# A change to a kernel

A Trainium2 kernel in raw Bass. Each change is traced through the code before it is run; then its result is given, and at the end why.

## The inputs

From the reference program:

~~~python
kernel_name = 'mk_gps_d1_gnn_r8_2e20fa'
~~~

The reference program's inputs, by name, type and shape:

~~~text
x: float32 [12500, 256]
src: int32 [212500]
dst: int32 [212500]
edge_weight: float32 [212500]
L0_gnn_W1: float32 [256, 256]
L0_gnn_b1: float32 [256]
L0_gnn_W2: float32 [256, 256]
L0_gnn_b2: float32 [256]
L0_gnn_eps: float32 [1]
L0_mix_w_qkv: float32 [768, 256, 5]
L0_mix_bn_gamma: float32 [768]
L0_mix_bn_beta: float32 [768]
L0_mix_w_dw: float32 [768, 1, 5]
L0_mix_w_pw: float32 [768, 32, 1]
L0_mix_w_res: float32 [256, 512, 1]
L0_mix_b_res: float32 [256]
L0_ffn_attention_mask: float32 [8, 1, 1, 512]
L0_ffn_wr: float32 [256, 1]
L0_ffn_br: float32 [1]
L0_ffn_w1: float32 [256, 1024]
L0_ffn_b1: float32 [1024]
L0_ffn_w2: float32 [1024, 256]
L0_ffn_b2: float32 [256]
~~~

## The kernel

This version passes the check below. Parts that the changes do not touch are left out, as marked.

~~~python
from contextlib import ExitStack
import numpy as np
import concourse.bass as bass
from concourse import mybir
ALU = mybir.AluOpType
# ... lines 6 to 11 stand in the diff
C = 2
QC = 6
# ... lines 14 to 20 stand in the diff
BALL = float(np.float32(1.0 - 1e-5))
AMAX = float(np.arctanh(np.float64(np.float32(1.0 - 1e-5))))
ATT_EPS = 1e-15
BIG = 1.0e6
LOWEST = -3.0e38
class Link:
    def __init__(self, eng, sem, per, i):
        self.eng, self.sem, self.per, self.n, self.i = eng, sem, per, 0, i
# ... lines 29 to 32 left out
    def close(self):
        assert self.n == self.per, (self.n, self.per)
def build(nc, a, out):
    x, src, dst, ew = a["x"], a["src"], a["dst"], a["edge_weight"]
    N, E = x.shape[0], src.shape[0]
    NT = -(-N // P)
    NS = NT // 2
    LAST = N - (NT - 1) * P
    ET = -(-E // P)
    EC = -(-ET // P)
    FULL, TAIL = E // P, E % P
    SLOTS = -(-E // (NT * P)) + 1
    STEP_SLOTS = 2 * SLOTS
    TURNS = STEP_SLOTS // RING
    TW = EC * P + SLOTS + 1
# ... lines 48 to 50 left out
    assert NT % (2 * G) == 0 and STEP_SLOTS % RING == 0 and TAIL
    with ExitStack() as ctx:
        def sb(name, shape, dt=F32):
            return ctx.enter_context(nc.sbuf_tensor(name, shape, dt))
        def psum(name, shape, dt=F32):
            return ctx.enter_context(nc.psum_tensor(name, shape, dt))
        def sem(name):
            return ctx.enter_context(nc.semaphore(name))
# ... lines 59 to 64 left out
        resident = sb("resident", [P, C * NT * P])
        h0T = resident[:, :].rearrange("p (c n) -> p c n", c=C)
        srcT = sb("srcT", [P, TW])
        dstT = sb("dstT", [P, TW])
        ewT = sb("ewT", [P, TW])
        msg = [sb(f"msg{s}", [P, D]) for s in range(RING)]
        sel = [sb(f"sel{s}", [P, P]) for s in range(RING)]
        src_stage = [sb(f"src_stage{h}", [P, SLOTS + 1], I32) for h in range(2)]
        rem_msg = sb("rem_msg", [P, D])
        rem_sel = sb("rem_sel", [P, P])
        rem_src = sb("rem_src", [P, 1], I32)
        bounds = sb("bounds", [1, 4 * NT], I32)
        ident = sb("ident", [P, P])
        zeros = sb("zeros", [P, P])
        ones = sb("ones", [P, P])
        below = sb("below", [P, P])
        iota = sb("iota", [P, P])
        tile_col = sb("tile_col", [P, NT])
        iota_t = [sb(f"iota_t{h}", [P, P]) for h in range(2)]
        wqkvT = sb("wqkvT", [P, C, QC * P])
        mixW = sb("mixW", [P, QC, P])
        wresT = sb("wresT", [P, 4, D])
        w1T = sb("w1T", [P, C, D])
        w2T = sb("w2T", [P, C, D])
        b2_row = sb("b2_row", [P, D])
        bres_row = sb("bres_row", [P, D])
        wr_row = sb("wr_row", [P, D])
        cols = sb("cols", [P, 64])
        b1_col, br_col, eps_col, eps1_col = cols[:, 0:2], cols[:, 2:3], cols[:, 3:4], cols[:, 4:5]
        gam, bet, wdw = cols[:, 8:14], cols[:, 14:20], cols[:, 20:26]
        bn_a, bn_b = cols[:, 26:32], cols[:, 32:38]
# ... lines 96 to 102 stand in the diff
                n *= s
            v = base[:, at:at + n]
            if len(shape) == 2:
                v = v.rearrange("p (a b) -> p a b", b=shape[1])
            if len(shape) == 3:
                v = v.rearrange("p (a b c) -> p a b c", b=shape[1], c=shape[2])
            return v
        banks = [psum(f"bank{b}", [P, 512]) for b in range(5)]
        qkv = psum("qkv", [P, 3, 2, 2, P])
# ... lines 112 to 153 left out
        def params_act(act):
            def load(dst_ap, src_ap):
                act.dma_start(dst_ap, src_ap).then_inc(params_landed, 16)
            load(wqkvT[:, :, :], a["wqkvT"][2].rearrange("(c p) o -> p c o", p=P))
# ... lines 158 to 160 left out
            load(wresT[:, :, :], a["wresT"].rearrange("(c p) o -> p c o", p=P))
            load(w1T[:, :, :], a["W1T"].rearrange("(c p) o -> p c o", p=P))
            load(w2T[:, :, :], a["W2T"].rearrange("(c p) o -> p c o", p=P))
            load(b2_row[:, :], a["b2"].partition_broadcast(P))
            load(bres_row[:, :], a["b_res"].partition_broadcast(P))
            load(wr_row[:, :], a["wr"].partition_broadcast(P))
            load(b1_col, a["b1"])
# ... lines 168 to 173 left out
        def tables_pool(pool):
# ... lines 175 to 186 left out
            g.affine_select(out=ident[:, :], in_=zeros[:, :], compare_op=ALU.not_equal, fill=1.0, base=0,
# ... lines 188 to 195 left out
        def tables_vector(dve):
# ... lines 197 to 203 left out
            v.memset(att_eps_col, ATT_EPS)
            v.memset(tiny_col, TINY)
# ... lines 206 to 209 left out
            v.tensor_reduce(ends[:, 0, :], rows[:, 1], AX_X, ALU.max)
            v.tensor_reduce(ends[:, 1, :], rows[:, 1], AX_X, ALU.min).then_inc(ends_ready, 1)
# ... lines 212 to 222 left out
            v.tensor_reduce(lohi[:NT, 0:1], tmp_m[:NT], AX_X, ALU.min)
# ... lines 224 to 227 left out
            v.tensor_scalar(lohi_i[:NT, 1:2], lohi[:NT, 0:1], float(ET), float(SLOTS), ALU.min, ALU.add)
            link(v.tensor_reduce(lohi[:NT, 2:3], tmp_m[:NT], AX_X, ALU.max))
            v.tensor_scalar(lohi_i[:NT, 2:3], lohi[:NT, 0:1], float(ET), float(SLOTS + 1), ALU.min, ALU.add)
            v.tensor_copy(lohi_i[:NT, 3:4], lohi[:NT, 2:3]).then_inc(bounds_ready, 1)
            link.close()
        def tables_tensor(pe):
            pe.wait_ge(consts_ready, N_CONST)
            pe.wait_ge(ends_ready, 1)
            for k in range(2):
                nc.tensor.transpose(banks[k][0:EC, 0:P], ends[:, k, :], ident[:, :]).then_inc(ends_turned, 1)
            for k in range(3 * EC):
# ... lines 239 to 242 left out
                nc.tensor.transpose(banks[k % 3][:, 0:P], rows[:, k // EC, k % EC, :], ident[:, :]
# ... lines 244 to 247 left out
        xb = [view(work, 1792 * h, G, D) for h in range(2)]
        hb = [view(work, 3584 + 1792 * h, G, D) for h in range(2)]
        st = [view(work, 7168 + 200 * h, 200) for h in range(2)]
# ... lines 251 to 258 left out
        qkv_flat = qkv[:, :, :, :, :].rearrange("p a b c d -> p a (b c d)")
# ... lines 260 to 306 left out
        def norm_vector(dve, stats_turn):
            v = nc.vector
            def step(g, h, landed):
# ... lines 310 to 317 left out
                if isinstance(g, int):
# ... lines 319 to 325 left out
                v.tensor_scalar(var[:, 1], mv[:, :, 1], TINY, None, ALU.add).then_inc(var_ready, 1)
# ... lines 327 to 338 left out
                link(v.reciprocal(den, den))
# ... lines 340 to 342 left out
                link.close()
# ... lines 344 to 351 left out
        def norm_scalar(act):
# ... lines 353 to 355 left out
            def step(g, h, used):
# ... lines 357 to 359 left out
                link(nc.scalar.activation(t, var, ACT.Ln))
                nc.scalar.activation(y, t, ACT.Exp, scale=-0.5).then_inc(rsqrt_seed, 1)
                link.close()
                act.wait_ge(ln_in, g + 1)
                nc.scalar.activation(ln, num, ACT.Ln).then_inc(ln_out, 1)
                act.wait_ge(s0_ready, g + 1)
                if used is not None:
                    act.wait_ge(gram_used, used)
                for k in range(G):
                    nc.scalar.activation(hb[h][:, k], xb[h][:, k], ACT.Copy, scale=s0[:, k:k + 1]
                                         ).then_inc(h0_ready, 1)
                for k in range(G):
                    counted(act, h0_turned, turned)
                    for c in range(C):
                        ins = nc.scalar.activation(h0T[:, c, bass.ds((g * G + k) * P, P)],
                                                   turn_bank[k][:, c * P:(c + 1) * P],
                                                   ACT.Copy, accum_out=h0_sums[:, c, bass.ds(g * G + k, 1)])
# ... lines 377 to 382 left out
        def norm_tensor(pe):
# ... lines 384 to 386 left out
            def step(g, h, first):
                for k in range(G):
# ... lines 389 to 391 left out
                    for c in range(C):
                        ins = nc.tensor.transpose(turn_bank[k][:, c * P:(c + 1) * P], hb[h][:, k, c * P:(c + 1) * P],
                                                  ident[:, :])
                    ins.then_inc(h0_turned, 1)
                    for c in range(C):
# ... lines 397 to 406 left out
        gsb = view(work, 0, C, D)
        gw = view(work, 512, C, QC * P)
        bn_t = view(work, 2048 + 64, 64)
# ... lines 410 to 413 left out
        def bn_scalar(act):
            link = Link(act, act_bn_link, 1, 0)
            act.wait_ge(bn_var_ready, 1)
            link(nc.scalar.activation(bn_t[:, 40:46], bn_t[:, 16:22], ACT.Ln))
            nc.scalar.activation(bn_y, bn_t[:, 40:46], ACT.Exp, scale=-0.5).then_inc(bn_seed, 1)
        act_bn_link = sem("act_bn_link")
        gw_banks = [[banks[0][:, :], banks[1][:, 0:D]], [banks[2][:, :], banks[3][:, 0:D]]]
        def bn_vector(dve):
# ... lines 422 to 428 left out
            link(v.tensor_reduce(mean, h0_sums[:, :, :], AX_X, ALU.add))
            v.tensor_scalar(mean, mean, 1.0 / N, None, ALU.mult)
            dve.wait_ge(gram_done, 1)
            v.tensor_scalar(gsb[:, :, :], gram.rearrange("p (c d) -> p c d", c=C), 1.0 / N, None, ALU.mult
                            ).then_inc(gram_read, 1)
            dve.wait_ge(params_landed, 16 * n_params)
            for q in range(QC):
# ... lines 436 to 438 left out
            for c in range(C):
                v.tensor_tensor(gw[:, c, 0:512], gw_banks[c][0], wqkvT[:, c, 0:512], ALU.mult)
                ins = v.tensor_tensor(gw[:, c, 512:768], gw_banks[c][1], wqkvT[:, c, 512:768], ALU.mult)
            ins.then_inc(gw_read, 1)
            dve.wait_ge(stat_done, 1)
            link(v.tensor_copy(hm, banks[4][:, 8:8 + QC]))
            link(v.tensor_tensor(t1, hm, hm, ALU.mult))
            link(v.tensor_tensor(t1, banks[4][:, 0:QC], t1, ALU.subtract))
# ... lines 447 to 450 left out
            link(v.tensor_tensor(bn_a, bn_y, gam, ALU.mult))
            link(v.tensor_tensor(t2, hm, bn_a, ALU.mult))
            v.tensor_tensor(bn_b, bet, t2, ALU.subtract).then_inc(bn_ready, 1)
            link.close()
        def bn_tensor(pe):
# ... lines 456 to 458 left out
            for c in range(C):
                for part, (o, n) in enumerate(((0, 512), (512, 256))):
                    for b in range(C):
                        ins = nc.tensor.matmul(gw_banks[c][part], gsb[:, b, c * P:(c + 1) * P], wqkvT[:, b, o:o + n],
                                               start=(b == 0), stop=(b == C - 1))
            ins.then_inc(gw_done, 1)
            pe.wait_ge(gw_read, 1)
            for q in range(QC):
                for c in range(C):
                    nc.tensor.matmul(banks[4][:, q:q + 1], gw[:, c, q * P:(q + 1) * P], ones[:, 0:1],
                                     start=(c == 0), stop=(c == C - 1))
                for c in range(C):
                    ins = nc.tensor.matmul(banks[4][:, 8 + q:9 + q], wqkvT[:, c, q * P:(q + 1) * P],
                                           bn_t[:, c:c + 1], start=(c == 0), stop=(c == C - 1))
            ins.then_inc(stat_done, 1)
        xin = [view(work, D * h, D) for h in range(2)]
        xnin = [view(work, 512 + D * h, D) for h in range(2)]
# ... lines 476 to 482 stand in the diff
        sup = [view(work, 5632 + D * h, D) for h in range(2)]
        supT = view(work, 6144, C, 2 * P)
        gT = view(work, 6656, C, 2 * P)
# ... lines 486 to 494 stand in the diff
        s_col = [m[:, 4:5] for m in mix_s]
        c_col = [m[:, 5:6] for m in mix_s]
        s_y = [m[:, 6:8] for m in mix_s]
        s_t = [m[:, 8:10] for m in mix_s]
        n3_y = [m[:, 10:11] for m in mix_s]
        n3_t = [m[:, 11:12] for m in mix_s]
        pair_s = view(work, 9344, 64)
        n4sq, n4_y, n4_t, n4, e4, f4 = (pair_s[:, 2 * q:2 * q + 2] for q in range(6))
# ... lines 503 to 506 left out
        sumk = [m[:, 16:32] for m in mix_s]
# ... lines 508 to 511 left out
        iota_ready = sem("iota_ready")
        h1_done, h2_ready, s2_done, nsq_ready, s_ready = (
            sem("h1_done"), sem("h2_ready"), sem("s2_done"), sem("nsq_ready"), sem("s_ready"))
        vs_ready, v_read, om_ready, n3_ready = sem("vs_ready"), sem("v_read"), sem("om_ready"), sem("n3_ready")
# ... lines 516 to 522 stand in the diff
        out_ready = sem("out_ready")
        xin_landed = [sem(f"xin_landed{h}") for h in range(2)]
        xnin_landed = [sem(f"xnin_landed{h}") for h in range(2)]
# ... lines 526 to 531 stand in the diff
        def row_range(t, first, n):
            return t[bass.ds(first, n), :] if not isinstance(first, int) else t[first:first + n, :]
        def remainder(eng, t, first, body):
            lo = eng.value_load(bounds[0:1, bass.ds(t * 4 + 1, 1)], min_val=0, max_val=ET + SLOTS)
            hi = eng.value_load(bounds[0:1, bass.ds(t * 4 + 3, 1)], min_val=0, max_val=ET)
            with eng.If(lo < hi):
                first(lo)
                lo1 = eng.value_load(bounds[0:1, bass.ds(t * 4 + 2, 1)], min_val=0, max_val=ET + SLOTS + 1)
# ... lines 540 to 542 left out
        def main_sync(sp):
            def load_xn(i, h):
                after(sp, sup_ready, i * 2 + (h - 1))
                sp.dma_start(xnin[h], row_range(xn_dram, i * (2 * P) + h * P, P)).then_inc(xnin_landed[h], 16)
            def load_x(j, h, n=P):
                after(sp, out_ready, j * 2)
                sp.dma_start(xin[h][:n], row_range(x, j * (2 * P) + h * P, n)).then_inc(xin_landed[h], 16)
# ... lines 550 to 571 left out
        def main_pool(pool):
# ... lines 573 to 577 left out
            stage = pool.alloc_register("stage_p")
            pool.reg_mov(stage, 1)
# ... lines 580 to 586 left out
            def rem_first(h):
                def first(m):
                    counted(pool, rem_used, rem)
                    nc.gpsimd.indirect_dma_start(
                        out=rem_msg[:, :], out_offset=None, in_=xn_dram[:, :],
                        in_offset=bass.IndirectOffsetOnAxis(ap=src_stage[h][:, SLOTS:SLOTS + 1], axis=0)
                    ).then_inc(rem_landed, 16)
                return first
            with pool.Fori(0, NS) as i:
                for h in range(2):
                    counted(pool, staged, stage)
                    for k in range(SLOTS):
                        q = (h * SLOTS + k) % RING
# ... lines 600 to 602 left out
                            in_offset=bass.IndirectOffsetOnAxis(ap=src_stage[h][:, k:k + 1], axis=0)
                        ).then_inc(msg_landed[q], 16)
                    remainder(pool, i * 2 + h, rem_first(h), rem_body)
        def main_scalar(act):
# ... lines 607 to 626 stand in the diff
                link(s.activation(n3_t[h], n3sq[h], ACT.Ln, bias=tiny_col))
                s.activation(n3_y[h], n3_t[h], ACT.Exp, scale=-0.5).then_inc(n3_ready, 1)
# ... lines 629 to 635 stand in the diff
                return s.activation(sq_ft[h], ft[h], ACT.Square, accum_out=n4sq[:, h:h + 1])
            def mix_n4_seed(i, link):
                link(mix_n4(i, 1))
                link(s.activation(n4_t, n4sq, ACT.Ln, bias=tiny_col))
                s.activation(n4_y, n4_t, ACT.Exp, scale=-0.5).then_inc(n4_ready, 1)
            def mix_exp(i):
                act.wait_ge(n4c_ready, i + 1)
                s.activation(e4, n4, ACT.Exp, scale=-2.0).then_inc(th_ready, 1)
            def tail_var_seed(j, link):
                act.wait_ge(var2_ready, j + 1)
                link(s.activation(tail_t, tail_var, ACT.Ln))
                s.activation(tail_y, tail_t, ACT.Exp, scale=-0.5).then_inc(var2_seed, 1)
# ... lines 648 to 700 stand in the diff
                step(i, i - 1)
            step(NS - 1, NS - 2)
            tail = Link(act, act_tail_link, 3, NS - 1)
            mix_n4_seed(NS - 1, tail)
            mix_exp(NS - 1)
            tail_supT(NS - 1, 0)
            tail_supT(NS - 1, 1)
            tail_g1(NS - 1)
# ... lines 709 to 715 stand in the diff
            dve.reg_mov(rem, 1)
            def one_hot(dst_ap, h, m):
                return v.tensor_scalar(dst_ap, iota_t[h][:, :], dstT[:, bass.ds(m, 1)], ewT[:, bass.ds(m, 1)],
                                       ALU.is_equal, ALU.mult)
            def first_tile(i, h):
                return dve.value_load(bounds[0:1, bass.ds(i * 8 + h * 4, 1)], min_val=0, max_val=ET)
            def start_tile(i, h):
                t = i * 2 + h
                lo = first_tile(i, h)
                after(dve, slot_used, i * STEP_SLOTS + (h * SLOTS - SLOTS + RING + 1))
                v.tensor_scalar(iota_t[h][:, :], iota[:, :], tile_col[:, bass.ds(t, 1)], None, ALU.add
                                ).then_inc(iota_ready, 1)
                v.tensor_scalar(src_stage[h][:, :], srcT[:, bass.ds(lo, SLOTS + 1)], 0.0, None, ALU.add
                                ).then_inc(staged, 1)
            def edge(i, k, lo):
                dve.wait_ge(slot_used, i * STEP_SLOTS + (k + 1))
                if k % SLOTS == 0:
                    dve.wait_ge(iota_ready, i * 2 + (k // SLOTS + 1))
                one_hot(sel[k % RING][:, :], k // SLOTS, lo + k % SLOTS).then_inc(sel_ready, 1)
                if k % SLOTS == SLOTS - 1:
                    rem_first(i, k // SLOTS)
            def rem_range(i, h, first):
                at = i * 8 + h * 4
                return (dve.value_load(bounds[0:1, bass.ds(at + first, 1)], min_val=0, max_val=ET + SLOTS + 1),
                        dve.value_load(bounds[0:1, bass.ds(at + 3, 1)], min_val=0, max_val=ET))
            def rem_first(i, h):
                lo, hi = rem_range(i, h, 1)
                with dve.If(lo < hi):
                    dve.wait_ge(rem_used, dve.snap(rem, min_val=1, max_val=1 << 20))
                    one_hot(rem_sel[:, :], h, lo).then_inc(rem_ready, 1)
                    dve.reg_add(rem, rem, 1)
            def rem_more(i, h):
                lo, hi = rem_range(i, h, 2)
                with dve.If(lo < hi):
                    with dve.Fori(lo, hi) as m:
                        dve.wait_ge(rem_used, dve.snap(rem, min_val=1, max_val=1 << 20))
# ... lines 752 to 778 stand in the diff
                dve.wait_ge(n3_ready, i * 2 + (h + 1))
                newton(v, link, n3_y[h], n3sq[h], n3_t[h])
                link(v.tensor_tensor(n3_t[h], s_col[h], s_col[h], ALU.mult))
# ... lines 782 to 788 stand in the diff
                newton(v, link, n4_y, n4sq, n4_t)
                v.tensor_tensor(n4, n4sq, n4_y, ALU.mult).then_inc(n4c_ready, 1)
            def mix_f(i, link):
                dve.wait_ge(th_ready, i + 1)
                link(v.tensor_scalar(n4_t, e4, 1.0, None, ALU.add))
                v.tensor_scalar(e4, e4, -1.0, 1.0, ALU.mult, ALU.add)
                link(v.reciprocal(n4_t, n4_t))
                link(v.tensor_tensor(e4, e4, n4_t, ALU.mult))
                link(v.scalar_tensor_tensor(f4, e4, BALL, n4_y, ALU.min, ALU.mult))
            def take_sup(i, h):
                dve.wait_ge(agg_done, i * 2 + (h + 1))
                dve.wait_ge(xnin_landed[h], i * 16 + 16)
                after(dve, sup_turned, i * 2 + (h - 1))
                v.scalar_tensor_tensor(sup[h], xnin[h], eps1_col, agg[h][:, 0:D], ALU.mult, ALU.add
                                       ).then_inc(sup_ready, 1)
# ... lines 804 to 810 stand in the diff
                v.bn_stats(tail_stats[h], x2b[h]).then_inc(stats_ready, 1)
                if isinstance(j, int):
                    dve.wait_ge(stats_ready, NG + 2 * j + h + 1)
                else:
                    counted(dve, stats_ready, stats_turn)
                link(v.bn_aggr(tail_mv[:, h], tail_stats[h]))
            def tail_variance(j):
                v.tensor_scalar(tail_var, tail_mv[:, :, 1], LN_EPS, None, ALU.add).then_inc(var2_ready, 1)
            def tail_rstd(j, link):
                dve.wait_ge(var2_seed, j + 1)
                newton(v, link, tail_y, tail_var, tail_t)
            def tail_out(j, h, link):
                after(dve, pair_stored[h], j * 16)
                after(dve, base_stored[h], j * 16)
                link(v.tensor_scalar(pair[h][:, 1], x2b[h], tail_mv[:, h, 0:1], tail_y[:, h:h + 1], ALU.subtract, ALU.mult))
                v.tensor_tensor_reduce(u_row, pair[h][:, 1], wr_row[:, :], 1.0, 0.0, ALU.mult, ALU.add, tail_acc[:, h:h + 1])
                link(v.tensor_tensor(pair[h][:, 0], x2b[h], pair[h][:, 1], ALU.add))
                v.tensor_scalar(route_w[:, bass.ds(j * 2 + h, 1)], tail_acc[:, h:h + 1], br_col, None, ALU.add
                                ).then_inc(out_ready, 1)
            def step(i, j):
                mix = Link(dve, mix_link, MIX_LINKS, i)
                tail = Link(dve, tail_link, TAIL_LINKS, j)
                last = isinstance(i, int) and i == NS - 1
                lo = first_tile(i, 0)
# ... lines 835 to 883 stand in the diff
                edge(0, k, lo)
            step(0, None)
            step(1, 0)
            dve.reg_mov(stats_turn, NG + 3)
# ... lines 888 to 891 left out
            tail = Link(dve, tail_link, TAIL_LINKS, NS - 1)
            mix_n4(NS - 1, tail)
            mix_f(NS - 1, tail)
            combine(NS - 1, 0, tail)
            combine(NS - 1, 1, tail)
            tail_variance(NS - 1)
            tail_rstd(NS - 1, tail)
            tail_out(NS - 1, 0, tail)
            tail_out(NS - 1, 1, tail)
            tail.close()
        def main_tensor(pe):
            te = nc.tensor
            rem = pe.alloc_register("rem_t")
            pe.reg_mov(rem, 1)
            def edge(i, k):
                h, q = k // SLOTS, k % RING
                if k % SLOTS == 0:
                    after(pe, sup_ready, i * 2 + (h - 1))
                pe.wait_ge(sel_ready, i * STEP_SLOTS + (k + 1))
                pe.wait_ge(msg_landed[q], i * (16 * TURNS) + 16 * (k // RING + 1))
                te.matmul(agg[h][:, 0:D], sel[q][:, :], msg[q][:, :], start=(k % SLOTS == 0), stop=False,
                          skip_group_check=True).then_inc(slot_used, 1)
            def end_tile(i, h):
                def body(m):
# ... lines 916 to 918 left out
                    te.matmul(agg[h][:, 0:D], rem_sel[:, :], rem_msg[:, :], start=False, stop=False,
                              skip_group_check=True).then_inc(rem_used, 1)
                    pe.reg_add(rem, rem, 1)
                remainder(pe, i * 2 + h, body, body)
# ... lines 923 to 933 stand in the diff
                pe.wait_ge(h2_ready, i * 3 + 3)
                after(pe, v_read, i * 2 + h)
                for k in range(QC):
                    lhs = h2T[:, k, h * P:(h + 1) * P]
                    te.transpose(qkv[:, k // 2, k % 2, 0, :], lhs, ident[:, :])
                    ins = te.matmul(qkv[:, k // 2, k % 2, 1, :], lhs, mixW[:, k, :], start=True, stop=True)
                ins.then_inc(s2_done, 1)
            def mix_outT(i, j, h):
# ... lines 942 to 984 stand in the diff
                for k in range(STEP_SLOTS):
                    edge(i, k)
# ... lines 987 to 1012 stand in the diff
            for q in range(3):
                mix_h1(0, q)
            step(0, None)
            step(1, 0)
# ... lines 1017 to 1019 left out
            tail_supT(NS - 1, 0)
            tail_supT(NS - 1, 1)
            tail_w1(NS - 1)
            tail_w2(NS - 1, 0)
            tail_w2(NS - 1, 1)
# ... lines 1025 to 1047 left out
        def route_pool(pool):
            pool.wait_ge(h1_done, 3 * NS)
# ... lines 1050 to 1062 left out
        def route_vector(dve):
# ... lines 1064 to 1068 left out
            v.tensor_reduce(cnt, flag, AX_X, ALU.add).then_inc(cnt_ready, 1)
# ... lines 1070 to 1078 left out
            with dve.Fori(0, BITS) as b:
# ... lines 1080 to 1082 left out
                v.tensor_reduce(cnt, flag, AX_X, ALU.add).then_inc(cnt_ready, 1)
# ... lines 1084 to 1089 left out
            v.tensor_reduce(part, gt, AX_X, ALU.add).then_inc(mask_ready, 1)
# ... lines 1091 to 1113 left out
            link.close()
        def route_tensor(pe):
            te = nc.tensor
            pe.wait_ge(cnt_ready, 1)
            pe.wait_ge(w2_read, 2 * NS)
            te.matmul(banks[0][:, 0:1], ones[:, :], cnt, start=True, stop=True).then_inc(tot_done, 1)
            with pe.Fori(0, BITS) as b:
                pe.wait_ge(cnt_ready, b + 2)
                te.matmul(banks[0][:, 0:1], ones[:, :], cnt, start=True, stop=True).then_inc(tot_done, 1)
            pe.wait_ge(mask_ready, 1)
            te.matmul(banks[1][:, 300:301], ones[:, :], part, start=True, stop=True)
            te.matmul(banks[1][:, 0:NT], below[:, :], eq, start=True, stop=True)
            te.matmul(banks[1][:, P:P + NT], ones[:, :], eq, start=True, stop=True).then_inc(prefix_done, 1)
            pe.wait_ge(sel_set, 1)
            te.matmul(banks[2][:, 0:NT], below[:, :], selm, start=True, stop=True)
            te.matmul(banks[2][:, P:P + NT], ones[:, :], selm, start=True, stop=True).then_inc(prefix2_done, 1)
            te.matmul(banks[3][:, 0:QW], zeros[:, :], zeros[:, 0:QW], start=True, stop=False,
                      skip_group_check=True).then_inc(hot_used, 2)
            with pe.Fori(0, NS) as i:
                for h in range(2):
                    pe.wait_ge(hot_ready, i * 2 + (h + 1))
                    te.matmul(banks[3][:, 0:QW], hot_r[h], hot_q[h], start=False, stop=False,
                              skip_group_check=True).then_inc(hot_used, 1)
            te.matmul(banks[3][:, 0:QW], zeros[:, :], zeros[:, 0:QW], start=False, stop=True,
# ... lines 1138 to 1141 left out
        fw1 = view(resident, 2048, C, HID)
# ... lines 1143 to 1146 left out
        xT = [view(resident, 8960 + 512 * f, C, 2 * P) for f in range(2)]
# ... lines 1148 to 1161 left out
        y_bank = qkv[:, 0].rearrange("p i s c -> p (i s c)")
        N_FFN_PARAMS = 4
        def ffn_load(act):
            act.wait_ge(h1_done, 3 * NS)
# ... lines 1166 to 1169 left out
        def ffn_pool(pool):
            stage, done = pool.alloc_register("stage_f"), pool.alloc_register("done_f")
            pool.reg_mov(stage, 1)
            pool.reg_mov(done, 1)
            def gather(g, f):
                if isinstance(g, int):
# ... lines 1176 to 1208 left out
        def ffn_scalar(act):
            s = nc.scalar
            def turned(g, f):
                act.wait_ge(x_turned, g + 1)
                after(act, hid_done, g * 4 - 4)
                s.activation(xT[f].rearrange("p c n -> p (c n)"), banks[0][:, :], ACT.Copy).then_inc(xT_ready, 1)
            def hidden(g):
                after(act, y_done, g)
                for q in range(4):
                    act.wait_ge(hid_done, g * 4 + (q + 1))
                    for e in range(2):
                        k = 2 * q + e
                        ins = s.activation(hT[:, k], hid_banks[q][:, e * D:(e + 1) * D], ACT.Gelu_apprx_tanh,
                                           bias=fb1[:, k:k + 1])
# ... lines 1223 to 1233 left out
        def ffn_vector(dve):
            v = nc.vector
            def stage(g, f):
# ... lines 1237 to 1274 left out
        def ffn_tensor(pe):
            te = nc.tensor
# ... lines 1277 to 1389 left out
~~~

## The check

Each version is built for the chip and then run in the instruction-level simulator with its race detector on. The run must end, and the outputs must be finite and agree with the reference within bounds. A version can fail by a data race, a semaphore race, a deadlock, NaN or inf, wrong values, a read of memory that it has not written, or a refusal by the build. The simulator fills memory that was never written with NaN and refuses most reads of bytes that still belong to an earlier tile.

## Change 1, to the kernel above

~~~diff
--- before.py
+++ after.py
@@ -6,6 +6,7 @@
 ACT = mybir.ActivationFunctionType
 F32 = mybir.dt.float32
 I32 = mybir.dt.int32
+BF16 = mybir.dt.bfloat16
 AX_X = mybir.AxisListType.X
 P = 128
 D = 256
@@ -14,7 +15,7 @@
 HID = 1024
 HC = HID // P
 RING = 12
-LEAD = 10
+LEAD = 8
 G = 7
 LN_EPS = 1e-5
 TINY = 1e-18
@@ -96,7 +97,7 @@
         att_eps_col, tiny_col = cols[:, 38:39], cols[:, 39:40]
         h0_sums = sb("h0_sums", [P, C, NT])
         route_w = sb("route_w", [P, NT])
-        work = sb("work", [P, 10688])
+        work = sb("work", [P, 11072])
         def view(base, at, *shape):
             n = 1
             for s in shape:
@@ -476,7 +477,8 @@
         h2T = view(work, 1024, QC, 2 * P)
         rk = view(work, 2560, 512)
         vs = view(work, 3072, 512)
-        ratio = view(work, 3584, 512)
+        v_raw = view(work, 3584, 512)
+        rq = view(work, 9408, 512)
         om = view(work, 4096, 512)
         outT = view(work, 4608, 4, P)
         ft = [view(work, 5120 + D * h, D) for h in range(2)]
@@ -486,9 +488,10 @@
         u_row = view(work, 7168, D)
         x2b = [view(work, 7424 + D * h, D) for h in range(2)]
         pair = [view(work, 7936, 2, D), view(work, 10176, 2, D)]
-        sq_ts = [view(work, 8448, QC, P), view(work, 9408, QC, P)]
-        sq_om = view(work, 8448, 512)
-        sq_ft = [view(work, 9408 + D * h, D) for h in range(2)]
+        sq_ts = view(work, 8448, QC * P).bitcast(BF16)
+        sq_t = view(work, 10688, QC * P // 2).bitcast(BF16).rearrange("p (k c) -> p k c", c=P)
+        sq_om = view(work, 8448, D).bitcast(BF16)
+        sq_ft = [view(work, 8832 + P * h, P).bitcast(BF16) for h in range(2)]
         mix_s = [view(work, 9216 + 64 * h, 64) for h in range(2)]
         nsq = [m[:, 0:2] for m in mix_s]
         n3sq = [m[:, 2:3] for m in mix_s]
@@ -516,7 +519,7 @@
         om_turned, outT_ready, ft_done, ft_read = (
             sem("om_turned"), sem("outT_ready"), sem("ft_done"), sem("ft_read"))
         n4_ready, n4c_ready, th_ready = sem("n4_ready"), sem("n4c_ready"), sem("th_ready")
-        tot_ready, s_seed, var2_ready, var2_seed = sem("tot_ready"), sem("s_seed"), sem("var2_ready"), sem("var2_seed")
+        s_seed, var2_ready, var2_seed = sem("s_seed"), sem("var2_ready"), sem("var2_seed")
         act_mix_link, act_tail_link = sem("act_mix_link"), sem("act_tail_link")
         sup_ready, sup_turned, supT_ready = sem("sup_ready"), sem("sup_turned"), sem("supT_ready")
         w1_done, g1_ready, w2_done, w2_read = sem("w1_done"), sem("g1_ready"), sem("w2_done"), sem("w2_read")
@@ -526,6 +529,10 @@
         pair_stored = [sem(f"pair_stored{h}") for h in range(2)]
         base_stored = [sem(f"base_stored{h}") for h in range(2)]
         mix_link, tail_link = sem("mix_link"), sem("tail_link")
+        H1_BANK, OUT_BANK, FT_BANK, SUP_BANK, W1_BANK, W2_BANK = (1, 0, 0), (0, 2), (2, 1), (2, 1), 0, (2, 1)
+        PE_AT = dict(supT=(1, 3), qkv=(2, 7), w1=8, w2=(11, 12), outT=(15, 27), ft=(18, 30), h1=(21, 24, 33))
+        DVE_AT = dict(scale=(4, 10), out=(6, 17), c=(12, 25), ft=(18, 31), sup=(SLOTS, 0), n4=1, f=3,
+                      combine=(14, 15), rstd=20, tail_out=(20, 22), stage=(2, 20))
         def after(eng, s, v):
             if not (isinstance(v, int) and v <= 0):
                 eng.wait_ge(s, v)
@@ -607,20 +614,22 @@
             s = nc.scalar
             def mix_norms(i, h):
                 act.wait_ge(s2_done, i * 2 + (h + 1))
-                after(act, om_ready, i * 2 + h)
-                s.activation(sq_ts[0], qkv[:, :, :, 0, :].rearrange("p r i c -> p (r i) c"),
+                s.activation(sq_t, qkv[:, :, :, 0, :].rearrange("p r i c -> p (r i) c"),
                              ACT.Square, accum_out=nsq[h][:, 0:1])
-                s.activation(sq_ts[1], qkv[:, :, :, 1, :].rearrange("p r i c -> p (r i) c"),
-                             ACT.Square, accum_out=nsq[h][:, 1:2])
-                s.activation(rk, qkv[:, 1].rearrange("p i s c -> p (i s c)"), ACT.Relu).then_inc(nsq_ready, 1)
+                s.activation(sq_ts, qkv.rearrange("p r i s c -> p (r i s c)"),
+                             ACT.Square, accum_out=nsq[h][:, 1:2]).then_inc(nsq_ready, 1)
             def mix_s_seed(i, h, link):
-                act.wait_ge(tot_ready, i * 2 + (h + 1))
-                link(s.activation(s_t[h], nsq[h], ACT.Ln))
+                act.wait_ge(nsq_ready, i * 2 + (h + 1))
+                link(s.activation(s_t[h], nsq[h], ACT.Ln, bias=tiny_col))
                 s.activation(s_y[h], s_t[h], ACT.Exp, scale=-0.5).then_inc(s_seed, 1)
             def mix_v(i, h):
                 act.wait_ge(s_ready, i * 2 + (h + 1))
-                s.activation(vs, qkv[:, 2].rearrange("p i s c -> p (i s c)"), ACT.Identity, scale=s_col[h],
-                             bias=att_eps_col).then_inc(vs_ready, 1)
+                after(act, om_ready, i * 2 + h)
+                q_in, k_in, v_in = (qkv[:, role].rearrange("p i s c -> p (i s c)") for role in range(3))
+                s.activation(vs, v_in, ACT.Identity, scale=s_col[h], bias=att_eps_col).then_inc(vs_ready, 1)
+                s.activation(rk, k_in, ACT.Relu)
+                s.activation(v_raw, v_in, ACT.Copy)
+                s.activation(rq, q_in, ACT.Relu).then_inc(v_read, 1)
             def mix_n3(i, h, link):
                 act.wait_ge(om_ready, i * 2 + (h + 1))
                 link(s.activation(sq_om, om, ACT.Square, accum_out=n3sq[h]))
@@ -629,7 +638,7 @@
             def mix_outT(i, h):
                 act.wait_ge(om_turned, i * 2 + (h + 1))
                 after(act, ft_done, i * 2 + h)
-                s.activation(outT.rearrange("p c n -> p (c n)"), banks[2 if h == 0 else 1][:, :], ACT.Copy
+                s.activation(outT.rearrange("p c n -> p (c n)"), banks[OUT_BANK[h]][:, :], ACT.Copy
                              ).then_inc(outT_ready, 1)
             def mix_n4(i, h):
                 act.wait_ge(ft_read, i * 2 + (h + 1))
@@ -648,53 +657,56 @@
             def tail_supT(j, h):
                 act.wait_ge(sup_turned, j * 2 + (h + 1))
                 after(act, w1_done, j)
-                s.activation(supT[:, :, h * P:(h + 1) * P], banks[h][:, 0:D].rearrange("p (c n) -> p c n", c=C),
+                s.activation(supT[:, :, h * P:(h + 1) * P], banks[SUP_BANK[h]][:, 0:D].rearrange("p (c n) -> p c n", c=C),
                              ACT.Copy).then_inc(supT_ready, 1)
             def tail_g1(j):
                 act.wait_ge(w1_done, j + 1)
                 after(act, w2_done, j * 2)
                 for c in range(C):
-                    ins = s.activation(gT[:, c], banks[2][:, c * D:(c + 1) * D], ACT.Relu, bias=b1_col[:, c:c + 1])
+                    ins = s.activation(gT[:, c], banks[W1_BANK][:, c * D:(c + 1) * D], ACT.Relu, bias=b1_col[:, c:c + 1])
                 ins.then_inc(g1_ready, 1)
-            def mix_h2(i):
+            def mix_h2(i, q):
                 after(act, s2_done, i * 2)
-                for q in range(3):
-                    act.wait_ge(h1_done, i * 3 + (q + 1))
-                    for e in range(2):
-                        k = 2 * q + e
-                        ins = s.activation(h2T[:, k], banks[q][:, e * D:(e + 1) * D], ACT.Relu,
-                                           scale=bn_a[:, k:k + 1], bias=bn_b[:, k:k + 1])
-                    ins.then_inc(h2_ready, 1)
+                act.wait_ge(h1_done, i * 3 + (q + 1))
+                for e in range(2):
+                    k = 2 * q + e
+                    ins = s.activation(h2T[:, k], banks[H1_BANK[q]][:, e * D:(e + 1) * D], ACT.Relu,
+                                       scale=bn_a[:, k:k + 1], bias=bn_b[:, k:k + 1])
+                ins.then_inc(h2_ready, 1)
             def step(i, j):
                 mix = Link(act, act_mix_link, 6, i)
                 tail = Link(act, act_tail_link, 3, j)
                 if j is not None:
                     mix_n4_seed(j, tail)
-                    mix_exp(j)
-                if j is not None:
                     tail_supT(j, 0)
                     tail_supT(j, 1)
                 mix_norms(i, 0)
+                mix_s_seed(i, 0, mix)
                 if j is not None:
+                    mix_exp(j)
                     tail_g1(j)
-                mix_s_seed(i, 0, mix)
                 mix_v(i, 0)
+                mix_norms(i, 1)
+                mix_s_seed(i, 1, mix)
                 mix_n3(i, 0, mix)
                 mix_outT(i, 0)
-                mix_norms(i, 1)
+                mix_v(i, 1)
                 if j is not None:
                     tail_var_seed(j, tail)
                     tail.close()
-                mix_s_seed(i, 1, mix)
-                mix_v(i, 1)
                 mix_n4(i, 0)
+                last = isinstance(i, int) and i == NS - 1
+                if not last:
+                    mix_h2(i + 1, 0)
+                    mix_h2(i + 1, 1)
                 mix_n3(i, 1, mix)
                 mix_outT(i, 1)
                 mix.close()
-                if not (isinstance(i, int) and i == NS - 1):
-                    mix_h2(i + 1)
+                if not last:
+                    mix_h2(i + 1, 2)
             act.wait_ge(bn_ready, 1)
-            mix_h2(0)
+            for q in range(3):
+                mix_h2(0, q)
             step(0, None)
             step(1, 0)
             with act.Fori(2, NS - 1) as i:
@@ -709,7 +721,6 @@
             tail_var_seed(NS - 1, tail)
             tail.close()
         MIX_LINKS, TAIL_LINKS = 24, 20
-        STAGE_AT = 2
         def main_vector(dve, stats_turn):
             v = nc.vector
             rem = dve.alloc_register("rem_v")
@@ -752,27 +763,20 @@
                         v.tensor_scalar(rem_src[:, :], srcT[:, bass.ds(m, 1)], 0.0, None, ALU.add)
                         one_hot(rem_sel[:, :], h, m).then_inc(rem_ready, 1)
                         dve.reg_add(rem, rem, 1)
-            def mix_norms(i, h, link):
-                dve.wait_ge(nsq_ready, i * 2 + (h + 1))
-                v.tensor_reduce(sumk[h], rk.rearrange("p (g d) -> p g d", d=32), AX_X, ALU.add)
-                link(v.scalar_tensor_tensor(nsq[h][:, 1:2], nsq[h][:, 0:1], TINY, nsq[h][:, 1:2], ALU.add, ALU.add))
-                v.tensor_scalar(nsq[h][:, 0:1], nsq[h][:, 0:1], TINY, None, ALU.add).then_inc(tot_ready, 1)
             def mix_scale(i, h, link):
                 dve.wait_ge(s_seed, i * 2 + (h + 1))
                 newton(v, link, s_y[h], nsq[h], s_t[h])
                 link(v.tensor_scalar(s_y[h], s_y[h], AMAX, 1.0, ALU.mult, ALU.min))
                 v.tensor_tensor(s_col[h], s_y[h][:, 0:1], s_y[h][:, 1:2], ALU.min).then_inc(s_ready, 1)
             def mix_out(i, h, link):
-                dve.wait_ge(s_ready, i * 2 + (h + 1))
                 dve.wait_ge(vs_ready, i * 2 + (h + 1))
-                link(v.reciprocal(ratio, vs))
-                link(v.scalar_tensor_tensor(ratio, qkv[:, 2].rearrange("p i s c -> p (i s c)"), s_col[h], ratio,
-                                            ALU.mult, ALU.mult))
+                link(v.reciprocal(vs, vs))
+                dve.wait_ge(v_read, i * 2 + (h + 1))
+                v.tensor_reduce(sumk[h], rk.rearrange("p (g d) -> p g d", d=32), AX_X, ALU.add)
+                link(v.scalar_tensor_tensor(v_raw, v_raw, s_col[h], vs, ALU.mult, ALU.mult))
                 after(dve, om_turned, i * 2 + h)
                 after(dve, n3_ready, i * 2 + h)
-                v.scalar_tensor_tensor(om, qkv[:, 0].rearrange("p i s c -> p (i s c)"), 0.0, ratio,
-                                       ALU.max, ALU.mult).then_inc(v_read, 1)
-                dve.wait_ge(v_read, i * 2 + (h + 1))
+                link(v.tensor_tensor(om, rq, v_raw, ALU.mult))
                 v.tensor_tensor(om.rearrange("p (g d) -> p g d", d=32), om.rearrange("p (g d) -> p g d", d=32),
                                 sumk[h].unsqueeze(2).broadcast_to([P, 16, 32]), ALU.mult).then_inc(om_ready, 1)
             def mix_c(i, h, link):
@@ -782,7 +786,7 @@
                 link(v.scalar_tensor_tensor(c_col[h], n3_y[h], AMAX, n3_t[h], ALU.mult, ALU.min))
             def mix_ft(i, h):
                 dve.wait_ge(ft_done, i * 2 + (h + 1))
-                v.scalar_tensor_tensor(ft[h], banks[0 if h == 0 else 2][:, 0:D], c_col[h], bres_row[:, :],
+                v.scalar_tensor_tensor(ft[h], banks[FT_BANK[h]][:, 0:D], c_col[h], bres_row[:, :],
                                        ALU.mult, ALU.add).then_inc(ft_read, 1)
             def mix_n4(i, link):
                 dve.wait_ge(n4_ready, i + 1)
@@ -804,7 +808,7 @@
             def combine(j, h, link):
                 dve.wait_ge(w2_done, j * 2 + (h + 1))
                 dve.wait_ge(xin_landed[h], j * 16 + 16)
-                v.tensor_tensor(u_row, xin[h], banks[h][:, 0:D], ALU.add).then_inc(w2_read, 1)
+                v.tensor_tensor(u_row, xin[h], banks[W2_BANK[h]][:, 0:D], ALU.add).then_inc(w2_read, 1)
                 dve.wait_ge(w2_read, j * 2 + (h + 1))
                 link(v.tensor_tensor(u_row, u_row, b2_row[:, :], ALU.add))
                 link(v.scalar_tensor_tensor(x2b[h], ft[h], f_col[h], u_row, ALU.mult, ALU.add))
@@ -835,49 +839,47 @@
                 for k in range(STEP_SLOTS):
                     ahead = k + LEAD
                     nxt = ahead >= STEP_SLOTS
-                    if ahead % SLOTS == 0 and not (last and nxt):
-                        lo = first_tile(i + nxt, ahead // SLOTS % 2)
                     if not (last and nxt):
                         edge(i + nxt, ahead % STEP_SLOTS, lo)
-                    if k == STAGE_AT:
+                    if (ahead + 1) % SLOTS == 0 and not (last and ahead + 1 == STEP_SLOTS):
+                        lo = first_tile(i + (ahead + 1 == STEP_SLOTS), (ahead + 1) // SLOTS % 2)
+                    if k % SLOTS == SLOTS - 1:
+                        rem_more(i, k // SLOTS)
+                    if k == DVE_AT["stage"][0]:
                         start_tile(i, 1)
-                    if k == SLOTS + STAGE_AT and not last:
+                    if k == DVE_AT["stage"][1] and not last:
                         start_tile(i + 1, 0)
                     if j is not None:
-                        if k == 0:
+                        if k == DVE_AT["sup"][1]:
                             take_sup(j, 1)
-                        if k == 2:
+                        if k == DVE_AT["n4"]:
                             mix_n4(j, tail)
-                        if k == 4:
+                        if k == DVE_AT["f"]:
                             mix_f(j, tail)
-                        if k == 12:
-                            combine(j, 0, tail)
-                        if k == 13:
-                            combine(j, 1, tail)
-                            tail_variance(j)
-                        if k == 22:
+                        for h in range(2):
+                            if k == DVE_AT["combine"][h]:
+                                combine(j, h, tail)
+                                if h == 1:
+                                    tail_variance(j)
+                        if k == DVE_AT["rstd"]:
                             tail_rstd(j, tail)
-                            tail_out(j, 0, tail)
-                        if k == 24:
-                            tail_out(j, 1, tail)
-                            tail.close()
-                    for h, (norms_at, scale_at, out_at, c_at, ft_at) in ((0, (5, 7, 9, 14, 17)),
-                                                                         (1, (16, 19, 20, 24, 30))):
-                        if k == norms_at:
-                            mix_norms(i, h, mix)
-                        if k == scale_at:
+                        for h in range(2):
+                            if k == DVE_AT["tail_out"][h]:
+                                tail_out(j, h, tail)
+                    for h in range(2):
+                        if k == DVE_AT["scale"][h]:
                             mix_scale(i, h, mix)
-                        if k == out_at:
+                        if k == DVE_AT["out"][h]:
                             mix_out(i, h, mix)
-                        if k == c_at:
+                        if k == DVE_AT["c"][h]:
                             mix_c(i, h, mix)
-                        if k == ft_at:
+                        if k == DVE_AT["ft"][h]:
                             mix_ft(i, h)
-                    if k == SLOTS:
+                    if k == DVE_AT["sup"][0]:
                         take_sup(i, 0)
-                    if k % SLOTS == SLOTS - 1:
-                        rem_more(i, k // SLOTS)
                 mix.close()
+                if j is not None:
+                    tail.close()
             start_tile(0, 0)
             lo = first_tile(0, 0)
             for k in range(LEAD):
@@ -923,11 +925,16 @@
                 te.matmul(agg[h][:, 0:1], zeros[:, :], zeros[:, 0:1], start=False, stop=True,
                           skip_group_check=True).then_inc(agg_done, 1)
             def mix_h1(i, q):
-                after(pe, ft_read if q != 1 else outT_ready, i * 2 - (1 if q == 0 else 0))
+                if q == 0:
+                    after(pe, w2_read, i * 2 - 2)
+                elif q == 1:
+                    after(pe, outT_ready, i * 2 - 1)
+                else:
+                    pe.wait_ge(h2_ready, i * 3 + 2)
                 for e in range(2):
                     k = 2 * q + e
                     for c in range(C):
-                        ins = te.matmul(banks[q][:, e * D:(e + 1) * D], wqkvT[:, c, k * P:(k + 1) * P],
+                        ins = te.matmul(banks[H1_BANK[q]][:, e * D:(e + 1) * D], wqkvT[:, c, k * P:(k + 1) * P],
                                         h0T[:, c, bass.ds(i * (2 * P), 2 * P)], start=(c == 0), stop=(c == C - 1))
                 ins.then_inc(h1_done, 1)
             def mix_qkv(i, h):
@@ -942,43 +949,46 @@
                 pe.wait_ge(om_ready, i * 2 + (h + 1))
                 if h == 0 and j is not None:
                     pe.wait_ge(g1_ready, j + 1)
-                if h == 1 and j is not None:
-                    pe.wait_ge(w2_read, j * 2 + 2)
+                if h == 1:
+                    pe.wait_ge(ft_read, i * 2 + 1)
                 for c in range(4):
-                    ins = te.transpose(banks[2 if h == 0 else 1][:, c * P:(c + 1) * P], om[:, c * P:(c + 1) * P],
+                    ins = te.transpose(banks[OUT_BANK[h]][:, c * P:(c + 1) * P], om[:, c * P:(c + 1) * P],
                                        ident[:, :])
                 ins.then_inc(om_turned, 1)
             def mix_ft(i, j, h):
                 pe.wait_ge(outT_ready, i * 2 + (h + 1))
                 if h == 0 and j is not None:
                     pe.wait_ge(w2_read, j * 2 + 1)
+                if h == 1:
+                    if isinstance(i, int) and i == NS - 1:
+                        pe.wait_ge(w2_read, j * 2 + 2)
+                    else:
+                        pe.wait_ge(h2_ready, i * 3 + 4)
                 for c in range(4):
-                    ins = te.matmul(banks[0 if h == 0 else 2][:, 0:D], outT[:, c], wresT[:, c],
+                    ins = te.matmul(banks[FT_BANK[h]][:, 0:D], outT[:, c], wresT[:, c],
                                     start=(c == 0), stop=(c == 3))
                 ins.then_inc(ft_done, 1)
             def tail_supT(j, h):
                 pe.wait_ge(sup_ready, j * 2 + (h + 1))
-                if isinstance(j, int) and j == NS - 1:
-                    pe.wait_ge(ft_read, 2 * NS)
-                    pe.wait_ge(outT_ready, 2 * NS)
-                else:
-                    pe.wait_ge(h2_ready, j * 3 + (4 + h))
+                pe.wait_ge(ft_read if h else outT_ready, j * 2 + 2)
                 for c in range(C):
-                    ins = te.transpose(banks[h][:, c * P:(c + 1) * P], sup[h][:, c * P:(c + 1) * P], ident[:, :])
+                    ins = te.transpose(banks[SUP_BANK[h]][:, c * P:(c + 1) * P], sup[h][:, c * P:(c + 1) * P], ident[:, :])
                 ins.then_inc(sup_turned, 1)
             def tail_w1(j):
                 pe.wait_ge(supT_ready, j * 2 + 2)
-                if not (isinstance(j, int) and j == NS - 1):
+                if isinstance(j, int) and j == NS - 1:
+                    pe.wait_ge(outT_ready, j * 2 + 1)
+                else:
                     pe.wait_ge(h2_ready, j * 3 + 6)
                 for m in range(C):
                     for c in range(C):
-                        ins = te.matmul(banks[2][:, m * D:(m + 1) * D], w1T[:, c, m * P:(m + 1) * P], supT[:, c],
+                        ins = te.matmul(banks[W1_BANK][:, m * D:(m + 1) * D], w1T[:, c, m * P:(m + 1) * P], supT[:, c],
                                         start=(c == 0), stop=(c == C - 1))
                 ins.then_inc(w1_done, 1)
             def tail_w2(j, h):
                 pe.wait_ge(g1_ready, j + 1)
                 for c in range(C):
-                    ins = te.matmul(banks[h][:, 0:D], gT[:, c, h * P:(h + 1) * P], w2T[:, c],
+                    ins = te.matmul(banks[W2_BANK[h]][:, 0:D], gT[:, c, h * P:(h + 1) * P], w2T[:, c],
                                     start=(c == 0), stop=(c == C - 1))
                 ins.then_inc(w2_done, 1)
             def step(i, j):
@@ -987,26 +997,24 @@
                     if k % SLOTS == SLOTS - 1:
                         end_tile(i, k // SLOTS)
                     if j is not None:
-                        if k in (1, 3):
-                            tail_supT(j, k // 2)
-                        if k == 5:
+                        for h in range(2):
+                            if k == PE_AT["supT"][h]:
+                                tail_supT(j, h)
+                        if k == PE_AT["w1"]:
                             tail_w1(j)
-                        if k in (8, 9):
-                            tail_w2(j, k - 8)
-                    if k == 2:
-                        mix_qkv(i, 0)
-                    if k == 15:
-                        mix_qkv(i, 1)
-                    if k == 14:
-                        mix_outT(i, j, 0)
-                    if k == 17:
-                        mix_ft(i, j, 0)
-                    if k == 25:
-                        mix_outT(i, j, 1)
-                    if k == 28:
-                        mix_ft(i, j, 1)
-                    if k in (32, 33, 35) and not (isinstance(i, int) and i == NS - 1):
-                        mix_h1(i + 1, (k - 31) // 2)
+                        for h in range(2):
+                            if k == PE_AT["w2"][h]:
+                                tail_w2(j, h)
+                    for h in range(2):
+                        if k == PE_AT["qkv"][h]:
+                            mix_qkv(i, h)
+                        if k == PE_AT["outT"][h]:
+                            mix_outT(i, j, h)
+                        if k == PE_AT["ft"][h]:
+                            mix_ft(i, j, h)
+                    for q in range(3):
+                        if k == PE_AT["h1"][q] and not (isinstance(i, int) and i == NS - 1):
+                            mix_h1(i + 1, q)
             pe.wait_ge(bn_ready, 1)
             te.matmul(agg[0][:, 0:1], zeros[:, :], zeros[:, 0:1], start=True, stop=True).then_inc(slot_used, RING)
             te.matmul(agg[0][:, 0:1], zeros[:, :], zeros[:, 0:1], start=True, stop=True).then_inc(rem_used, 1)
~~~

### Trace

1. Hunks in order.
- `BF16` added; `LEAD` 10 to 8; `work` 10688 to 11072 columns.
- `ratio` becomes `v_raw` (3584); new `rq` (9408).
- `sq_ts`, `sq_t`, `sq_om`, `sq_ft` become bf16 scratch views.
- `tot_ready` removed; bank tables, `PE_AT`, `DVE_AT` added.
- ScalarE: `mix_norms` rewritten; `mix_s_seed` waits on `nsq_ready`; `mix_v` writes `vs`, `rk`, `v_raw`, `rq` and increments `v_read`; `mix_h2` split by `q`; `step` reordered.
- VectorE: `mix_norms` removed; `mix_out` works in SBUF; banks renamed; `step` reordered.
- TensorE: new waits in `mix_h1`, `mix_outT`, `mix_ft`, `tail_supT`, `tail_w1`; new positions.

2. Sizes. The old code placed `mix_h1` at k = 35, so STEP_SLOTS is at least 36 and a multiple of 12; 36 fits the positions, so SLOTS = 18.

3. Layout in fp32 columns. `sq_ts` is 8448..9216, 1536 bf16, matching the whole `qkv` (3·2·2·128). `sq_om` is 8448..8704 and `sq_ft` is 8832..8960 and 8960..9088, both inside `sq_ts`. `rq` is 9408..9920, after `pair_s` (9344..9408) and before `pair[1]` (10176). `sq_t` is 10688..11072. Growth is 1536 bytes per partition.

4. Link counts. Old VectorE mix links per h: 1 in `mix_norms`, 2 in `mix_out`. New: 3 in `mix_out` (`reciprocal`, `scalar_tensor_tensor`, `tensor_tensor`). MIX_LINKS = 24 still holds. ScalarE mix: `mix_s_seed` 1, `mix_n3` 2, times 2 = 6. Tail: 2 + 1 = 3. No assert fires.

5. Values. `nsq[1]` is now the sum of squares over all of `qkv`, equal to the old `nsq0 + nsq1`. TINY moves into the `Ln` bias only; `newton` sees `nsq` without it, which differs only at a zero norm. `v_raw * s_col / vs`, then `rq * v_raw`, then `sumk`, reproduce the old product. The bf16 outputs are scratch; the Trainium skill, "ScalarE activation tables: per-element evaluation and per-set limits", states that the accumulator adds the fp32 results, so the sums keep their precision.

6. Does ScalarE write one scratch twice without order? `sq_ts` now covers `sq_om` and both `sq_ft`. ScalarE order in a step: `mix_n4_seed(j)` (writes `sq_ft[1]`), `mix_norms(i,0)`, `mix_norms(i,1)`, `mix_n3(i,0)`, `mix_n4(i,0)`, `mix_n3(i,1)`.
- `sq_ft[1]` to `sq_ts`(i,0): `link(mix_n4(i, 1))` closes it.
- `sq_ts`(i,h) to everything after: `act.wait_ge(nsq_ready, i * 2 + (h + 1))` follows its increment.
- `sq_om`(i,1) to the next step: linked in `mix_n3`.
- `sq_ft[0]`(i) carries no increment, but the linked `sq_om`(i,1) write follows it on the same in-order queue before the next `sq_ts`. The same pattern orders `sq_t` behind `nsq_ready`. `Link.__call__` is left out.

7. `vs`, `rk`, `v_raw`, `rq`. Writer `mix_v(i,h)` waits `after(act, om_ready, i * 2 + h)`; for (0,1) that is 1, the last instruction of `mix_out(0,0)`, behind its linked reads and the `sumk` reduce. Readers wait on `vs_ready` and `v_read`; `v_read` sits on the last of the four activations. `sumk` is written before a linked instruction and read two links later. In the mix stage `qkv` is now read only by ScalarE, and `after(pe, v_read, i * 2 + h)` still guards its rewrite. `nsq[h]` and `s_t[h]` rewrites follow `s_ready` of the previous step, already awaited in `mix_v`.

8. Bank 0 in step i: w1(j) at 8, outT0 at 15, h1(i+1,1) at 24, h1(i+1,2) at 33.
- w1 waits `h2_ready` 3j+6, which is `mix_h2(i,2)`, the last reader.
- outT0 waits `g1_ready` j+1. In step 0 it is covered by `mix_qkv`'s `h2_ready` 3.
- h1(i+1,1) waits `outT_ready` 2(i+1)-1 = 2i+1, the copy of outT0.
- h1(i+1,2) waits `h2_ready` 3(i+1)+2, the read of q = 1.
- Prologue: h1(0,2) waits for 2, supplied by `mix_h2(0,1)` after `h1_done` 2.
- Epilogue w1 waits `outT_ready` 2j+1. Each handover has its wait.

9. Bank 1: supT1 at 3, w2(1) at 12, h1(i+1,0) at 21, ft1 at 30.
- supT1 waits `ft_read` 2j+2, the read of ft1(j).
- w2(1) follows w1's `supT_ready` 2j+2.
- h1(i+1,0) waits `w2_read` 2i = 2j+2, `combine(j,1)`; for i = 0 it needs h2(0,0), already awaited.
- ft1 waits `h2_ready` 3i+4; the last step waits `w2_read` 2j+2 instead. Closed.

10. Bank 2: supT0 at 1, w2(0) at 11, ft0 at 18, outT1 at 27. supT0 waits `outT_ready` 2j+2; w2(0) follows `supT_ready`; ft0 waits `w2_read` 2j+1; outT1 waits `ft_read` 2i+1. Every accumulation group finishes before the next `start=True` in its bank.

11. Is there a wait cycle? VectorE at k waits `slot_used` ≥ k+9 for edge k+8. With the RING pre-increment that holds once TensorE has done edge k-4. TensorE edge k needs VectorE at k-8.
- PE supT0 (1): `sup_ready` from the previous step. PE supT1 (3): `take_sup(j,1)` at DVE 0.
- ACT `mix_exp` needs DVE n4 (1), which needs `mix_n4_seed`, first in the step.
- PE qkv1 (7) needs `v_read` from ACT `mix_v(i,0)`. In ScalarE's new `step`, `tail_g1(j)` precedes `mix_v(i, 0)` and begins with `act.wait_ge(w1_done, j + 1)`.
- `w1_done` is incremented by `tail_w1(j)` at PE k = 8, from `w1=8`, after `mix_qkv(i,1)` at k = 7, from `qkv=(2, 7)`.

12. With numbers. Step 0 has j None, so no `tail_g1`; `v_read` reaches 2. Step (1,0): TensorE at k = 7 runs `mix_qkv(1,1)` with `after(pe, v_read, 3)`. The third increment belongs to `mix_v(1,0)`. ScalarE reaches it only past `tail_g1(0)`, waiting `w1_done` ≥ 1. The only incrementer is `tail_w1(0)`, at k = 8 on the blocked TensorE stream. The old code had w1 at 5 and qkv1 at 15, which is why it ran. `v_read` now has no other incrementer, the VectorE one being removed. TensorE waits on ScalarE and ScalarE on TensorE, on every schedule.

13. Anything earlier? Step 0: DVE scale0 (4), out0 (6), scale1 (10), c0 (12), out1 (17, needs `om_turned` from PE 15), ft0 (18), c1 (25), ft1 (31) all resolve. PE 15 needs DVE only through k = 7. `lo` switches at k = 9 and 27, before edges 18 and 0. `start_tile(0,1)` at 2 precedes PE's remainder at 17. Step 0 completes without a cycle.

14. Weighing. Steps 3 to 10 show no build refusal and no unordered access before step (1,0); the weakest spots are the unlinked ScalarE scratch writes of step 6, possible at most. The cycle of step 12 is certain. The forecast is a hang at k = 7 of the second step, TensorE on `v_read` ≥ 3 and ScalarE on `w1_done` ≥ 1.

Verdict before the run: it deadlocks (chance of passing: 2 in 100).

### Result

The version deadlocked.

~~~text
DeadlockException: Deadlock detected!
simulate(): machine quiescent with 43 timeline(s) still parked — deadlock:
  core 0 I-1547: parked on SemWait { wait: SyncWait { sync_type: semaphore, id: 188, ant_name: Some("w1_done"), wait_mode: sem_ge_imm, wait_value: Some(1), wait_reg: None }, receive_overhead_ns: 8 }
  core 0 I-196: parked on SemWait { wait: SyncWait { sync_type: semaphore, id: 192, ant_name: Some("out_ready"), wait_mode: sem_ge_imm, wait_value: Some(1), wait_reg: None }, receive_overhead_ns: 0 }
  core 0 I-3244: parked on SemWait { wait: SyncWait { sync_type: semaphore, id: 169, ant_name: Some("vs_ready"), wait_mode: sem_ge_imm, wait_value: Some(3), wait_reg: None }, receive_overhead_ns: 7 }
  core 0 I-531: parked on SemWait { wait: SyncWait { sync_type: semaphore, id: 144, ant_name: Some("slot_used"), wait_mode: sem_ge_reg, wait_value: None, wait_reg: Some("Pool_Pool_turn_p_snap_528") }, receive_overhead_ns: 8 }
  core 0 I-6491: parked on SemWait { wait: SyncWait { sync_type: semaphore, id: 170, ant_name: Some("v_read"), wait_mode: sem_ge_imm, wait_value: Some(3), wait_reg: None }, receive_overhead_ns: 29 }
[cut]
~~~

## Trying a fix

Steps 11 and 12 found this cycle. I-1547 is ScalarE in `tail_g1(0)` at `w1_done` ≥ 1, and I-6491 is TensorE in `mix_qkv(1, 1)` at `v_read` ≥ 3. The repair must place `tail_w1` before the second `mix_qkv`; its own waits need nothing from that call.

~~~diff
--- before.py
+++ after.py
@@ -531,5 +531,5 @@
         mix_link, tail_link = sem("mix_link"), sem("tail_link")
         H1_BANK, OUT_BANK, FT_BANK, SUP_BANK, W1_BANK, W2_BANK = (1, 0, 0), (0, 2), (2, 1), (2, 1), 0, (2, 1)
-        PE_AT = dict(supT=(1, 3), qkv=(2, 7), w1=8, w2=(11, 12), outT=(15, 27), ft=(18, 30), h1=(21, 24, 33))
+        PE_AT = dict(supT=(1, 3), qkv=(2, 7), w1=6, w2=(11, 12), outT=(15, 27), ft=(18, 30), h1=(21, 24, 33))
         DVE_AT = dict(scale=(4, 10), out=(6, 17), c=(12, 25), ft=(18, 31), sup=(SLOTS, 0), n4=1, f=3,
                       combine=(14, 15), rstd=20, tail_out=(20, 22), stage=(2, 20))
~~~

At k = 6 `tail_w1` needs `supT_ready` 2j+2, which ScalarE gives before `mix_norms(i, 0)`, and `h2_ready` 3j+6 from the previous step. `tail_g1` then passes, `mix_v(i, 0)` follows, and `v_read` frees k = 7. Bank 0 keeps both handovers by semaphore, and no count changes. The remaining waits of a full step show no second cycle. The risk is a race or a left-out line that the hang concealed. Chance of passing: 86 in 100.

The patched version passed the check.

The run confirms that placing `tail_w1` ahead of the second `mix_qkv` is enough to end the hang and that nothing else the check looks for was hidden behind it; the patched version was not run on a chip. The patch cures the cycle and keeps the rest of the change. It gives up only the later place of `tail_w1`. Moving `mix_v(i, 0)` above `tail_g1(j)` on ScalarE is another place to mend. So the try's word "must" is too strong: placing `tail_w1` before the second `mix_qkv` is one way to break the cycle, not the only one.

## Why change 1 failed

The rule is that each engine runs its stream in program order, so a wait blocks every increment behind it. It comes from the independent instruction streams that meet only through semaphores.

The original kernel also ran `tail_g1` before `mix_v`, but there `tail_w1` at `k == 5` came before `mix_qkv(i, 1)` at `k == 15`.

A chip would hang too: the Trainium skill, "Debugging Trainium Hangs", lists unsatisfiable semaphore waits as a cause of hangs.

The trace in hindsight. Steps 11 and 12 decided it, and they hold.

Step 2 inferred STEP_SLOTS = 36 without the input shapes; the cycle needs only k = 7 before k = 8. Step 5 is too narrow in saying that the moved `TINY` differs only at a zero norm: it also matters where `nsq` is nonzero but not large beside `TINY`. Step 6 rested on the left-out `Link.__call__` and on queue order standing for completion of the unlinked `sq_ft[0]` and `sq_t` writes. The patched version keeps those writes and the arithmetic of step 5, so the check accepts both; that settles nothing about the chip. Step 13's claim that step 0 completes agrees with waits parked at value 3.

To carry over. When a raw Bass change moves stage positions in one engine's loop or reorders another engine's calls, take each wait, find the instruction that supplies its count, and check every wait ahead of that instruction on its own engine for a path back. Run it for the first step in which the conditional `j is not None` stages are present, not only step 0.
